# A change to a kernel

A Trainium2 kernel in Tile for eight cores. Each change is traced through the code before it is run; then its result is given, and at the end why.

## The inputs

From the reference program:

~~~python
kernel_name = 'mk_conv_preact_d2_conv_nchw32_r4_3a4aba'
~~~

The reference program's inputs, by name, type and shape, before any split over the cores:

~~~text
x: bfloat16 [8, 32, 128, 128]
L0_conv_weight: bfloat16 [32, 32, 3, 3]
L0_conv_bias: bfloat16 [32]
L1_conv_weight1: bfloat16 [32, 32, 36]
L1_conv_weight2: bfloat16 [32, 32, 36]
~~~

## The kernel

This version passes the check below.

~~~python
from contextlib import ExitStack
import numpy as np
from concourse import mybir
import concourse.bass as bass
from concourse.libnrt import PhysicalAddress, get_dma_mask_from_physical, logical_to_physical_core_id
A = mybir.AluOpType
AF = mybir.ActivationFunctionType
X = mybir.AxisListType.X
BF = mybir.dt.bfloat16
F32 = mybir.dt.float32
F16 = mybir.dt.float16
EPS = 1e-5
TAPS = [
    ((1, 1), [(0, 1.0)]),
    ((1, 2), [(15, 0.0317460335791111), (22, 0.9682539701461792)]),
    ((1, 0), [(18, 0.01587301678955555), (19, 0.01587301678955555), (25, 0.4841269850730896), (26, 0.4841269850730896)]),
    ((2, 1), [(16, 0.007936508394777775), (17, 0.02380952425301075), (23, 0.2420634925365448), (24, 0.726190447807312)]),
    ((0, 1), [(20, 0.02380952425301075), (21, 0.007936508394777775), (27, 0.726190447807312), (28, 0.2420634925365448)]),
]
def input_shard_spec():
    return {}
def _consts():
    k = np.arange(128)
    mg1 = (k[:, None] // 2 == k[None] // 2) / 16.0
    mg2 = ((k[:, None] % 32) // 2 == (k[None] % 32) // 2) / 64.0
    mi2 = (k[:, None] % 32 == k[None] % 32) / 32.0
    return np.concatenate([mg1, mg2, mi2], 1).astype(np.float32)
def kernel(tc, ins, outs):
    nc = tc.nc
    x, w0, b0, w1, w2 = (ins[k] for k in ("x", "L0_conv_weight", "L0_conv_bias", "L1_conv_weight1", "L1_conv_weight2"))
    o = outs[0]
    V, S, G, PE = nc.vector, nc.scalar, nc.gpsimd, nc.tensor
    ET = mybir.EngineType
    cn = nc.inline_tensor(_consts())
    with ExitStack() as es:
        sb = es.enter_context(tc.sbuf_pool(name="sb", bufs=1))
        tp = es.enter_context(tc.sbuf_pool(name="tp", bufs=2))
        t4 = es.enter_context(tc.sbuf_pool(name="t4", bufs=4))
        pc = es.enter_context(tc.tile_pool(name="pc", bufs=8, space=bass.MemoryType.PSUM))
        def T(shape, dt, name):
            return sb.tile(shape, dt, name=name)
        def bank():
            return pc.tile([128, 512], F32, name="pc")
        pid = nc.sync.partition_id()
        prev = (pid + 7) % 8
        nxt = (pid + 1) % 8
        es.enter_context(tc.manual_schedule(engines={ET.PE, ET.DVE, ET.Activation, ET.Pool, ET.SP}))
        wn0 = T([32, 32, 9], BF, "wn0")
        wn = T([64, 32, 36], BF, "wn")
        bn = T([32, 1], BF, "bn")
        cst = T([128, 384], F32, "cst")
        S.dma_start(out=wn0[:], in_=w0.rearrange("o i a b -> o i (a b)"))
        S.dma_start(out=bn[:], in_=b0.rearrange("(o u) -> o u", u=1))
        S.dma_start(out=cst[:], in_=cn[:, :])
        mg1, mg2, mi2 = (cst[:, 128 * i:128 * i + 128] for i in range(3))
        xq = [T([128, 22, 128], BF, f"xq{s}") for s in range(2)]
        xr = [T([128, 4, 8, 128], BF, f"xr{s}") for s in range(2)]
        xvs = [x[4 * s:4 * s + 4].rearrange("b c h w -> (b c) h w") for s in range(2)]
        xps = [x[4 * s:4 * s + 4].rearrange("b c h w -> c b h w") for s in range(2)]
        for s in range(2):
            nc.sync.dma_start(out=xq[s][:, 3:19, :], in_=xvs[s][:, bass.ds(pid * 16, 16), :])
        for s in range(2):
            nc.sync.dma_start(out=xq[s][:, 0:3, :], in_=xvs[s][:, bass.ds(prev * 16 + 13, 3), :])
            nc.sync.dma_start(out=xq[s][:, 19:22, :], in_=xvs[s][:, bass.ds(nxt * 16, 3), :])
            if s == 0:
                nc.sync.dma_start(out=wn[0:32], in_=w1[:, :, :])
                nc.sync.dma_start(out=wn[32:64], in_=w2[:, :, :])
        for s in range(2):
            d, xp = xr[s], xps[s]
            nc.sync.dma_start(out=d[0:32, :, 2:8, :], in_=xp[:, :, bass.ds(pid * 16, 6), :])
            nc.sync.dma_start(out=d[32:64], in_=xp[:, :, bass.ds(pid * 16 + 2, 8), :])
            nc.sync.dma_start(out=d[64:96], in_=xp[:, :, bass.ds(pid * 16 + 6, 8), :])
            nc.sync.dma_start(out=d[96:128, :, 0:6, :], in_=xp[:, :, bass.ds(pid * 16 + 10, 6), :])
            nc.sync.dma_start(out=d[0:32, :, 0:2, :], in_=xp[:, :, bass.ds(prev * 16 + 14, 2), :])
            nc.sync.dma_start(out=d[96:128, :, 6:8, :], in_=xp[:, :, bass.ds(nxt * 16, 2), :])
        epsb = T([128, 1], F32, "epsb")
        G.memset(epsb[:], EPS)
        warm = T([128, 1], F32, "warm")
        S.activation(warm[:], epsb[:], AF.Sqrt)
        ones = T([128, 128], F32, "ones")
        G.memset(ones[:], 1.0)
        ident = T([128, 128], F32, "ident")
        G.affine_select(out=ident[:], in_=ones[:], pattern=[[-1, 128]], base=0, channel_multiplier=1, compare_op=A.is_equal, fill=0.0)
        idb = T([128, 128], BF, "idb")
        G.tensor_copy(idb[:], ident[:])
        idh = T([32, 32], F16, "idh")
        G.tensor_copy(idh[:], ident[0:32, 0:32])
        sel = T([32, 4, 32], F32, "sel")
        G.tensor_copy(sel[:], ident[0:32, 0:32].unsqueeze(1).to_broadcast([32, 4, 32]))
        c1536 = T([128, 1], F32, "c1536")
        G.memset(c1536[:], 1536.0)
        zero = T([128, 64], F32, "zero")
        G.memset(zero[:], 0.0)
        Q = [T([128, 22, 130], F16, f"q{s}") for s in range(2)]
        Y = [T([128, 4, 8, 130], BF, f"y{s}") for s in range(2)]
        C1 = [T([128, 18, 130], BF, f"c1_{s}") for s in range(2)]
        RL = [T([128, 18, 130], BF, f"rl{s}") for s in range(2)]
        C2 = [T([128, 4, 512], BF, f"c2_{s}") for s in range(2)]
        for s in range(2):
            G.memset(Q[s][:, :, 0:130:129], 1536.0)
            G.memset(RL[s][:, :, 0:130:129], 0.0)
        sw1 = T([32, 1], F32, "sw1")
        V.tensor_reduce(out=sw1[:], in_=wn0[:].rearrange("p a b -> p (a b)"), axis=X, op=A.max, apply_absolute_value=True)
        dsw = T([32, 32], F32, "dsw")
        V.tensor_scalar(out=dsw[:], in0=ident[0:32, 0:32], scalar1=sw1[:], scalar2=None, op0=A.mult)
        psw = bank()
        PE.matmul(psw[:, 0:32], ones[0:32, :], dsw[:], start=True, stop=True)
        swb = T([128, 1], F32, "swb")
        V.reduce_max(out=swb[:], in_=psw[:, 0:32], axis=X)
        isw = T([128, 1], F32, "isw")
        V.reciprocal(out=isw[:], in_=swb[:])
        MAG = 12582912.0
        qf = T([32, 9, 32], F32, "qf")
        qn = T([32, 9, 32], F16, "qn")
        V.tensor_scalar(out=isw[:], in0=isw[:], scalar1=127.0, scalar2=None, op0=A.mult)
        V.tensor_scalar(out=qf[:], in0=wn0[:].rearrange("p i t -> p t i"), scalar1=isw[0:32, :], scalar2=MAG, op0=A.mult, op1=A.add)
        V.tensor_scalar(out=qf[:], in0=qf[:], scalar1=-MAG, scalar2=127.0, op0=A.add, op1=A.min)
        G.tensor_scalar(out=qn[:], in0=qf[:], scalar1=-127.0, scalar2=None, op0=A.max)
        pid_g = nc.gpsimd.partition_id()
        mtab = T([128, 2, 8], F32, "mtab")
        G.memset(mtab[:], 1.0)
        G.memset(mtab[:, 0, 0:1], 0.0)
        G.memset(mtab[:, 1, 7:8], 0.0)
        mk = T([128, 2], F32, "mk")
        G.tensor_copy(mk[:], mtab[:, :, bass.ds(pid_g, 1)].rearrange("p a u -> p (a u)"))
        cmk = T([128, 2], F32, "cmk")
        G.tensor_scalar(out=cmk[:], in0=mk[:], scalar1=-1.0, scalar2=1.0, op0=A.mult, op1=A.add)
        st1 = T([128, 2, 4], F32, "st1")
        own = [xq[s][:, 3:19, :].rearrange("p h w -> p (h w)") for s in range(2)]
        for s in range(2):
            f = [tp.tile([128, 1024], BF, name=f"fold{k}") for k in range(2)]
            ops = (A.max, A.min)
            for k in range(2):
                V.tensor_tensor(out=f[k][:], in0=own[s][:, 0:1024], in1=own[s][:, 1024:2048], op=ops[k])
            n = 512
            while n >= 128:
                for k in range(2):
                    V.tensor_tensor(out=f[k][:, 0:n], in0=f[k][:, 0:n], in1=f[k][:, n:2 * n], op=ops[k])
                n //= 2
            V.tensor_reduce(out=st1[:, s, 2:3], in_=f[0][:, 0:128], axis=X, op=A.max)
            V.tensor_reduce(out=st1[:, s, 3:4], in_=f[1][:, 0:128], axis=X, op=A.min)
        V.tensor_scalar(out=st1[:, :, 3], in0=st1[:, :, 3], scalar1=-1.0, scalar2=None, op0=A.mult)
        WL0 = T([128, 9, 32], F16, "WL0")
        WL = [T([128, 5, 32], BF, f"WLd{i}") for i in range(2)]
        def spread(dst, src, row, e, taps):
            p0 = bank()
            for t in range(taps):
                for g in range(4):
                    PE.matmul(p0[32 * g:32 * g + 32, 32 * t:32 * t + 32], src[row:row + 32, t, :], e, start=True, stop=True)
            S.activation(dst[:].rearrange("p t o -> p (t o)"), p0[:, 0:32 * taps], AF.Identity)
        for s in range(2):
            pf = bank()
            for j in range(16):
                PE.matmul(pf[:, 0:128], own[s][:, 128 * j:128 * j + 128], idb[:], start=j == 0, stop=j == 15)
            jk = tp.tile([128, 2048], BF, name="jk")
            S.activation(jk[:], own[s], AF.Square, scale=float(1.0 / np.sqrt(2048.0)), accum_out=st1[:, s, 1:2])
            fs = tp.tile([128, 128], F32, name="fs")
            S.activation(fs[:], pf[:, 0:128], AF.Identity, scale=1.0 / 2048)
            pm1 = bank()
            PE.matmul(pm1[:, 0:1], fs[:], ones[:, 0:1], start=True, stop=True)
            S.activation(st1[:, s, 0:1], pm1[:, 0:1], AF.Identity)
            if s == 0:
                spread(WL0, qn, 0, idh[:], 9)
        al1 = T([128, 8, 2, 4], F32, "al1")
        alg = [T([128, 8, 4, 2], F32, f"alg{s}") for s in range(2)]
        ali = [T([128, 8, 4, 6], F32, f"ali{s}") for s in range(2)]
        alj = [T([128, 8, 4, 2], F32, f"alj{s}") for s in range(2)]
        rb = [T([128, 8, 4, 512], BF, f"rb{s}") for s in range(2)]
        ob = [T([128, 4, 512], BF, f"ob{s}") for s in range(2)]
        bufs = [al1[:]] + [t[:] for l in (alg, ali, alj, rb) for t in l]
        cc = es.enter_context(tc.collective(replica_groups=[list(range(8))], shared_outs=bufs, sems=21))
        sem = list(cc.sems)
        def exch(al, st, k):
            cc.remote_dma_broadcast_einops(al, st, remote_sem=sem[k], repeat="R p f -> S p R f")
            cc.wait_inc(sem[k], 16, acquire=[al])
        def fl(ap):
            return ap.rearrange("p r a b -> p r (a b)")
        exch(fl(al1[:]), st1[:].rearrange("p s k -> p (s k)"), 0)
        acc = T([64, 5, 32], F32, "acc")
        kn = T([64, 5, 32], BF, "kn")
        for n in range(4):
            for t, (_, terms) in enumerate(TAPS):
                if n < len(terms):
                    k, c = terms[n]
                    dst = kn[:, t, :] if n == len(terms) - 1 else acc[:, t, :]
                    if n == 0:
                        V.tensor_scalar(out=dst, in0=wn[:, :, k], scalar1=c, scalar2=None, op0=A.mult)
                    else:
                        V.scalar_tensor_tensor(out=dst, in0=wn[:, :, k], scalar=c, in1=acc[:, t, :], op0=A.mult, op1=A.add)
        bq = T([32, 2], F32, "bq")
        V.reduce_sum(out=bq[:, 1:2], in_=qn[:].rearrange("p t i -> p (t i)"), axis=X)
        G.tensor_scalar(out=bq[:, 1:2], in0=bq[:, 1:2], scalar1=-1536.0, scalar2=None, op0=A.mult)
        G.tensor_copy(bq[:, 0:1], bn[:])
        def moments(pref, mat, al):
            n, k = al.shape[2], al.shape[3]
            pg = bank()
            PE.matmul(pg[:, 0:8 * n * k], mat, al.rearrange("p r s k -> p (r s k)"), start=True, stop=True)
            mm = T([128, n, 2], F32, pref + "mm")
            V.tensor_reduce(out=mm[:], in_=pg[:, 0:8 * n * k].rearrange("p (r s k) -> p s k r", r=8, s=n)[:, :, 0:2, :], axis=X, op=A.add)
            nv = T([128, n], F32, pref + "nv")
            V.tensor_tensor(out=nv[:], in0=mm[:, :, 0], in1=mm[:, :, 0], op=A.mult)
            V.tensor_tensor(out=nv[:], in0=mm[:, :, 1], in1=nv[:], op=A.subtract)
            sd = T([128, n], F32, pref + "sd")
            S.activation(sd[:], nv[:], AF.Sqrt, bias=epsb[:])
            return mm, sd
        def recip(pref, sd, n):
            r = T([128, n], F32, pref + "r")
            V.reciprocal(out=r[:], in_=sd[:])
            return r
        mx = T([128, 2, 2], F32, "mx")
        V.tensor_reduce(out=mx[:], in_=al1[:, :, :, 2:4].rearrange("p r s k -> p s k r"), axis=X, op=A.max)
        mm1, sd1 = moments("g1", mg1, al1[:])
        mean = mm1[:, :, 0]
        va = T([128, 2], F32, "va")
        vb = T([128, 2], F32, "vb")
        nm = T([128, 2], F32, "nm")
        V.tensor_tensor(out=va[:], in0=mx[:, :, 0], in1=mean, op=A.subtract)
        V.tensor_tensor(out=vb[:], in0=mx[:, :, 1], in1=mean, op=A.add)
        V.tensor_scalar(out=nm[:], in0=mean, scalar1=-1.0, scalar2=None, op0=A.mult)
        V.tensor_tensor(out=va[:], in0=va[:], in1=vb[:], op=A.max)
        r1 = recip("g1", sd1, 2)
        vm = T([128, 1], F32, "vm")
        V.tensor_tensor(out=va[:], in0=va[:], in1=r1[:], op=A.mult)
        V.tensor_tensor(out=vm[:], in0=va[:, 0:1], in1=va[:, 1:2], op=A.max)
        dg = T([128, 128], F32, "dg")
        V.tensor_scalar(out=dg[:], in0=ident[:], scalar1=vm[:], scalar2=None, op0=A.mult)
        pd = bank()
        PE.matmul(pd[:, 0:128], ones[:], dg[:], start=True, stop=True)
        sx = T([128, 1], F32, "sx")
        V.reduce_max(out=sx[:], in_=pd[:, 0:128], axis=X)
        isx = T([128, 1], F32, "isx")
        V.reciprocal(out=isx[:], in_=sx[:])
        qa = T([128, 2], F32, "qa")
        V.tensor_scalar(out=qa[:], in0=r1[:], scalar1=isx[:], scalar2=127.0, op0=A.mult, op1=A.mult)
        qb = T([128, 2], F32, "qb")
        for s in range(2):
            V.scalar_tensor_tensor(out=qb[:, s:s + 1], in0=nm[:, s:s + 1], scalar=qa[:, s:s + 1], in1=c1536[:], op0=A.mult, op1=A.add)
        qah = T([128, 2, 2], F32, "qah")
        qbh = T([128, 2, 2], F32, "qbh")
        for e in range(2):
            G.tensor_scalar(out=qah[:, e, :], in0=qa[:], scalar1=mk[:, e:e + 1], scalar2=None, op0=A.mult)
            G.tensor_scalar(out=qbh[:, e, :], in0=qb[:], scalar1=-1536.0, scalar2=mk[:, e:e + 1], op0=A.add, op1=A.mult)
            G.tensor_scalar(out=qbh[:, e, :], in0=qbh[:, e, :], scalar1=1536.0, scalar2=None, op0=A.add)
        pbq = bank()
        PE.matmul(pbq[:, 0:2], sel[:].rearrange("p g c -> p (g c)"), bq[:], start=True, stop=True)
        bqs = T([128, 2], F32, "bqs")
        S.activation(bqs[:], pbq[:, 0:2], AF.Identity)
        sc = T([128, 1], F32, "sc")
        G.tensor_scalar(out=sc[:], in0=sx[:], scalar1=swb[:], scalar2=1.0 / 16129.0, op0=A.mult, op1=A.mult)
        bcor = T([128, 1], F32, "bcor")
        G.tensor_scalar(out=bcor[:], in0=bqs[:, 1:2], scalar1=sc[:], scalar2=bqs[:, 0:1], op0=A.mult, op1=A.add)
        for i in range(2):
            spread(WL[i], kn, 32 * i, idb[32 * i:32 * i + 32, 32 * i:32 * i + 32], 5)
        def quant(s):
            for lo, hi, a, b in ((3, 19, qa[:, s:s + 1], qb[:, s:s + 1]), (0, 3, qah[:, 0, s:s + 1], qbh[:, 0, s:s + 1]), (19, 22, qah[:, 1, s:s + 1], qbh[:, 1, s:s + 1])):
                v = Q[s][:, lo:hi, 1:129]
                V.tensor_scalar(out=v, in0=xq[s][:, lo:hi, :], scalar1=a, scalar2=b, op0=A.mult, op1=A.add)
                V.tensor_scalar(out=v, in0=v, scalar1=1663.0, scalar2=1409.0, op0=A.min, op1=A.max)
        stg = [T([128, 4, 2], F32, f"stg{s}") for s in range(2)]
        bsg = [T([128, 4, 6], F32, f"bsg{s}") for s in range(2)]
        def ex2(st, bs):
            for i in range(4):
                V.bn_aggr(out=st[:, i, :], in_=bs[:, i, :])
            sq = tp.tile([128, 4], F32, name="sq")
            V.tensor_tensor(out=sq[:], in0=st[:, :, 0], in1=st[:, :, 0], op=A.mult)
            V.tensor_tensor(out=st[:, :, 1], in0=st[:, :, 1], in1=sq[:], op=A.add)
        def c0_mm(s, halo):
            p = [bank() for _ in range(4)]
            def taps(lo, hi):
                for t in range(lo, hi):
                    dy, dx = t // 3, t % 3
                    for i in range(4):
                        rows = slice(32 * i, 32 * i + 32)
                        for q in range(4):
                            b = 4 * q + dy
                            if halo:
                                rhs = Q[s][rows, b:b + 8, dx:dx + 128].rearrange("p (a two) w -> p a two w", two=2)[:, 0:4:3]
                            else:
                                rhs = Q[s][rows, b + 2:b + 6, dx:dx + 128]
                            PE.matmul(p[i][32 * q:32 * q + 32, :], WL0[rows, t, :], rhs, start=t == 0, stop=t == 8)
            return p, taps
        def c0_evac(p):
            cv = []
            for i in range(4):
                c = t4.tile([128, 4, 128], BF, name="cv")
                S.activation(c[:].rearrange("p a w -> p (a w)"), p[i][:], AF.Identity, bias=bcor[:], scale=sc[:])
                cv.append(c)
            return cv
        def c0_own(s, cv):
            for i in range(4):
                yo = Y[s][:, i, 2:6, 1:129]
                V.tensor_tensor(out=yo, in0=xr[s][:, i, 2:6, :], in1=cv[i][:], op=A.add)
                V.bn_stats(out=bsg[s][:, i, :], in_=yo)
            ex2(stg[s], bsg[s])
            exch(fl(alg[s][:]), stg[s][:].rearrange("p a b -> p (a b)"), 1 + s)
        def c0_halo(s, cv):
            for i in range(4):
                V.tensor_tensor(out=Y[s][:, i].rearrange("p (a two) w -> p a two w", two=2)[:, 0:4:3, :, 1:129],
                                in0=xr[s][:, i].rearrange("p (a two) w -> p a two w", two=2)[:, 0:4:3],
                                in1=cv[i][:].rearrange("p (a two) w -> p a two w", two=2), op=A.add)
            for e, row in ((0, 1), (1, 6)):
                g = slice(0, 32) if e == 0 else slice(96, 128)
                v = Y[s][g, :, row, 1:129]
                V.tensor_scalar(out=v, in0=v, scalar1=mk[g, e:e + 1], scalar2=None, op0=A.mult)
        W1s = [T([128, 4, 5, 32], BF, f"W1_{s}") for s in range(2)]
        mob = [T([128, 4, 2], BF, f"mob{s}") for s in range(2)]
        def gn2(s):
            mm, sd = moments(f"g2{s}", mg2, alg[s][:])
            G.tensor_tensor(out=Y[s][:, :, :, 0:130:129], in0=zero[:].rearrange("p (i a b) -> p i a b", i=4, b=2),
                            in1=mm[:, :, 0:1].unsqueeze(3).to_broadcast([128, 4, 8, 2]), op=A.add)
            for e in range(2):
                G.tensor_scalar(out=mob[s][:, :, e], in0=mm[:, :, 0], scalar1=cmk[:, e:e + 1], scalar2=None, op0=A.mult)
            r = recip(f"g2{s}", sd, 4)
            for i in range(4):
                if i < 2:
                    V.tensor_scalar(out=W1s[s][:, i], in0=WL[0][:], scalar1=r[:, i:i + 1], scalar2=None, op0=A.mult)
                else:
                    S.activation(W1s[s][:, i], WL[0][:], AF.Identity, scale=r[:, i:i + 1])
        def c1_own(s):
            p = [bank() for _ in range(4)]
            for t, ((dy, dx), _) in enumerate(TAPS):
                for q in range(4):
                    rows = slice(32 * q, 32 * q + 32)
                    for i in range(4):
                        last = t == 4 and q in (1, 2)
                        PE.matmul(p[q][32 * i:32 * i + 32, :], W1s[s][rows, i, t, :], Y[s][rows, i, 1 + dy:5 + dy, dx:dx + 128], start=t == 0, stop=last)
            for i in range(4):
                for q, t, e, c in ((0, 4, 0, 0), (3, 3, 1, 384)):
                    rows = slice(32 * q, 32 * q + 32)
                    PE.matmul(p[q][32 * i:32 * i + 32, c:c + 128], W1s[s][rows, i, t, :], mob[s][rows, i, e:e + 1].to_broadcast([32, 128]), start=False, stop=True)
            return p
        bsi = [T([128, 4, 6], F32, f"bsi{s}") for s in range(2)]
        def c1_post(s, p):
            for q in range(4):
                d = C1[s][:, 1 + 4 * q:5 + 4 * q, 1:129]
                S.activation(d, p[q][:].rearrange("p (a w) -> p a w", w=128), AF.Identity)
                V.bn_stats(out=bsi[s][:, q, :], in_=d)
            exch(fl(ali[s][:]), bsi[s][:].rearrange("p a b -> p (a b)"), 3 + s)
        def c1_halo(s):
            p = [bank() for _ in range(2)]
            for t, ((dy, dx), _) in enumerate(TAPS):
                for e, q, b in ((0, 0, 0), (1, 3, 5)):
                    rows = slice(32 * q, 32 * q + 32)
                    for i in range(4):
                        PE.matmul(p[e][32 * i:32 * i + 32, 0:128], W1s[s][rows, i, t, :], Y[s][rows, i, b + dy, dx:dx + 128], start=t == 0, stop=t == 4)
            for e in range(2):
                S.activation(C1[s][:, 17 * e, 1:129], p[e][:, 0:128], AF.Identity, scale=mk[:, e:e + 1])
        W2a = [T([128, 5, 32], BF, f"W2a{s}") for s in range(2)]
        W2b = [T([128, 5, 32], BF, f"W2b{s}") for s in range(2)]
        moi = [T([128, 2], BF, f"moi{s}") for s in range(2)]
        def in1(s):
            mv = T([128, 2], F32, f"imv{s}")
            V.bn_aggr(out=mv[:], in_=ali[s][:].rearrange("p r a b -> p (r a b)"))
            m = mv[:, 0:1]
            sd = T([128, 1], F32, f"isd{s}")
            S.activation(sd[:], mv[:, 1:2], AF.Sqrt, bias=epsb[:])
            G.tensor_scalar(out=C1[s][:, :, 0:130:129], in0=zero[:, 0:36].rearrange("p (a b) -> p a b", b=2), scalar1=m, scalar2=None, op0=A.add)
            G.tensor_scalar(out=moi[s][:], in0=cmk[:], scalar1=m, scalar2=None, op0=A.mult)
            nmk = T([128, 2], F32, f"nmk{s}")
            G.tensor_scalar(out=nmk[:], in0=mk[:], scalar1=m, scalar2=-1.0, op0=A.mult, op1=A.mult)
            V.tensor_scalar(out=RL[s][:, 1:17, 1:129], in0=C1[s][:, 1:17, 1:129], scalar1=m, scalar2=0.0, op0=A.subtract, op1=A.max)
            r = T([128, 1], F32, f"ir{s}")
            V.reciprocal(out=r[:], in_=sd[:])
            V.tensor_scalar(out=W2a[s][:], in0=WL[1][:], scalar1=r[:], scalar2=0.2, op0=A.mult, op1=A.mult)
            V.tensor_scalar(out=W2b[s][:], in0=WL[1][:], scalar1=r[:], scalar2=0.8, op0=A.mult, op1=A.mult)
            for e in range(2):
                V.tensor_scalar(out=RL[s][:, 17 * e, 1:129], in0=C1[s][:, 17 * e, 1:129], scalar1=nmk[:, e:e + 1], scalar2=0.0, op0=A.add, op1=A.max)
        stj = [T([128, 4, 2], F32, f"stj{s}") for s in range(2)]
        bsj = [T([128, 4, 6], F32, f"bsj{s}") for s in range(2)]
        def c2_mm(s):
            p = [bank() for _ in range(4)]
            n = 0
            for src, w in ((C1[s], W2a[s]), (RL[s], W2b[s])):
                for t, ((dy, dx), _) in enumerate(TAPS):
                    for i in range(4):
                        rows = slice(32 * i, 32 * i + 32)
                        for q in range(4):
                            PE.matmul(p[i][32 * q:32 * q + 32, :], w[rows, t, :], src[rows, 4 * q + dy:4 * q + dy + 4, dx:dx + 128], start=n == 0, stop=n == 9 and q in (1, 2))
                    n += 1
            for i in range(4):
                rows = slice(32 * i, 32 * i + 32)
                for q, t, e, c in ((0, 4, 0, 0), (3, 3, 1, 384)):
                    PE.matmul(p[i][32 * q:32 * q + 32, c:c + 128], W2a[s][rows, t, :], moi[s][rows, e:e + 1].to_broadcast([32, 128]), start=False, stop=True)
            return p
        def c2_post(s, p):
            for i in range(4):
                S.activation(C2[s][:, i, :], p[i][:], AF.Identity)
                V.bn_stats(out=bsj[s][:, i, :], in_=C2[s][:, i, :])
            ex2(stj[s], bsj[s])
            exch(fl(alj[s][:]), stj[s][:].rearrange("p a b -> p (a b)"), 5 + s)
        def in2(s):
            mm, sd = moments(f"i2{s}", mi2, alj[s][:])
            r = recip(f"i2{s}", sd, 4)
            ab = T([128, 3, 4], F32, f"jab{s}")
            V.tensor_scalar(out=ab[:, 0, :], in0=r[:], scalar1=0.8, scalar2=None, op0=A.mult)
            V.scalar_tensor_tensor(out=ab[:, 1, :], in0=mm[:, :, 0], scalar=-0.8, in1=r[:], op0=A.mult, op1=A.mult)
            V.tensor_scalar(out=ab[:, 2, :], in0=r[:], scalar1=0.2, scalar2=None, op0=A.mult)
            for i in range(4):
                rl = t4.tile([128, 512], BF, name="rl2")
                c = C2[s][:, i, :]
                c2 = t4.tile([128, 512], BF, name="c2n")
                S.activation(rl[:], c, AF.Relu, bias=ab[:, 1, i:i + 1], scale=ab[:, 0, i:i + 1])
                V.tensor_scalar(out=c2[:], in0=c, scalar1=mm[:, i, 0:1], scalar2=ab[:, 2, i:i + 1], op0=A.subtract, op1=A.mult)
                c2v = c2[:].rearrange("p (a w) -> p a w", w=128)
                V.tensor_tensor(out=c2v, in0=c2v, in1=Y[s][:, i, 2:6, 1:129], op=A.add)
                V.tensor_tensor(out=ob[s][:, i, :], in0=c2[:], in1=rl[:], op=A.add)
        def gather(s):
            ov = o[4 * s:4 * s + 4].rearrange("i c (r q a) w -> r q c i (a w)", r=8, q=4)
            def store(src, r):
                for q in range(4):
                    nc.sync.dma_start(out=ov[r, q], in_=src[32 * q:32 * q + 32])
            for arm in tc.SwitchCoreId([ET.Pool, ET.SP]):
                lg = arm.logical
                r = lg % 8
                base = lg - r
                dphys = logical_to_physical_core_id(base, arm.node_id_4, trn_type="TRN2")
                pa = PhysicalAddress.from_phys(dphys)
                mask = get_dma_mask_from_physical(arm.pa.phys, dphys)
                if r == 0:
                    store(ob[s][:], 0)
                    for q in range(1, 8):
                        sp = logical_to_physical_core_id(base + q, arm.node_id_4, trn_type="TRN2")
                        tot = bin(get_dma_mask_from_physical(sp, dphys)).count("1")
                        cc.wait_inc(sem[7 + 7 * s + q - 1], tot, acquire=[rb[s][:, q]])
                        store(rb[s][:, q], q)
                else:
                    cc.remote_dma(rb[s][:, r].rearrange("p a b -> p (a b)"), ob[s][:].rearrange("p a b -> p (a b)"), remote_sem=sem[7 + 7 * s + r - 1], pid=pa.pnc, routing_id=pa.rid, dma_engine_mask=mask)
        quant(0)
        pa_, ta = c0_mm(0, False)
        ta(0, 9)
        quant(1)
        cva = c0_evac(pa_)
        ph, th = c0_mm(0, True)
        th(0, 9)
        c0_own(0, cva)
        cvh = c0_evac(ph)
        pb_, tb = c0_mm(1, False)
        tb(0, 9)
        c0_halo(0, cvh)
        cvb = c0_evac(pb_)
        gn2(0)
        pbh, tbh = c0_mm(1, True)
        tbh(0, 5)
        pa1 = c1_own(0)
        tbh(5, 9)
        c0_own(1, cvb)
        c1_post(0, pa1)
        c1_halo(0)
        cvbh = c0_evac(pbh)
        c0_halo(1, cvbh)
        in1(0)
        pa2 = c2_mm(0)
        gn2(1)
        pb1 = c1_own(1)
        c2_post(0, pa2)
        c1_post(1, pb1)
        c1_halo(1)
        in2(0)
        in1(1)
        pb2 = c2_mm(1)
        c2_post(1, pb2)
        in2(1)
        gather(0)
        gather(1)
~~~

## The check

Each version is built for the chip and then run in the instruction-level simulator with its race detector on. The run must end, and the outputs must be finite and agree with the reference within bounds. A version can fail by a data race, a semaphore race, a deadlock, NaN or inf, wrong values, a read of memory that it has not written, or a refusal by the build. The simulator fills memory that was never written with NaN and refuses most reads of bytes that still belong to an earlier tile. Tile gives a tile its slot at its first write; tiles of one tag take their slots in the order in which the code first writes them, while other ready work may be reordered; a deadlock over slots is found when the kernel is built.

## Change 1, to the kernel above

~~~diff
--- before.py
+++ after.py
@@ -22,8 +22,8 @@
 def _consts():
     k = np.arange(128)
     mg1 = (k[:, None] // 2 == k[None] // 2) / 16.0
-    mg2 = ((k[:, None] % 32) // 2 == (k[None] % 32) // 2) / 64.0
-    mi2 = (k[:, None] % 32 == k[None] % 32) / 32.0
+    mg2 = ((k[:, None] % 32) // 2 == (k[None] % 32) // 2) / (64.0 * 512)
+    mi2 = (k[:, None] % 32 == k[None] % 32) / (32.0 * 512)
     return np.concatenate([mg1, mg2, mi2], 1).astype(np.float32)
 def kernel(tc, ins, outs):
     nc = tc.nc
@@ -45,6 +45,15 @@
         prev = (pid + 7) % 8
         nxt = (pid + 1) % 8
         es.enter_context(tc.manual_schedule(engines={ET.PE, ET.DVE, ET.Activation, ET.Pool, ET.SP}))
+        al1 = T([128, 8, 2, 4], F32, "al1")
+        alg = [T([128, 8, 4, 2], F32, f"alg{s}") for s in range(2)]
+        ali = [T([128, 8, 4, 6], F32, f"ali{s}") for s in range(2)]
+        alj = [T([128, 8, 4, 2], F32, f"alj{s}") for s in range(2)]
+        rb = [T([128, 8, 4, 512], BF, f"rb{s}") for s in range(2)]
+        ob = [T([128, 4, 512], BF, f"ob{s}") for s in range(2)]
+        bufs = [al1[:]] + [t[:] for l in (alg, ali, alj, rb) for t in l]
+        cc = es.enter_context(tc.collective(replica_groups=[list(range(8))], shared_outs=bufs, sems=35))
+        sem = list(cc.sems)
         wn0 = T([32, 32, 9], BF, "wn0")
         wn = T([64, 32, 36], BF, "wn")
         bn = T([32, 1], BF, "bn")
@@ -65,14 +74,19 @@
             if s == 0:
                 nc.sync.dma_start(out=wn[0:32], in_=w1[:, :, :])
                 nc.sync.dma_start(out=wn[32:64], in_=w2[:, :, :])
-        for s in range(2):
-            d, xp = xr[s], xps[s]
-            nc.sync.dma_start(out=d[0:32, :, 2:8, :], in_=xp[:, :, bass.ds(pid * 16, 6), :])
-            nc.sync.dma_start(out=d[32:64], in_=xp[:, :, bass.ds(pid * 16 + 2, 8), :])
-            nc.sync.dma_start(out=d[64:96], in_=xp[:, :, bass.ds(pid * 16 + 6, 8), :])
-            nc.sync.dma_start(out=d[96:128, :, 0:6, :], in_=xp[:, :, bass.ds(pid * 16 + 10, 6), :])
-            nc.sync.dma_start(out=d[0:32, :, 0:2, :], in_=xp[:, :, bass.ds(prev * 16 + 14, 2), :])
-            nc.sync.dma_start(out=d[96:128, :, 6:8, :], in_=xp[:, :, bass.ds(nxt * 16, 2), :])
+        def load_xr(after):
+            for s in range(2):
+                d, xp = xr[s], xps[s]
+                for n, (dst, src) in enumerate((
+                        (d[0:32, :, 2:8, :], xp[:, :, bass.ds(pid * 16, 6), :]),
+                        (d[32:64], xp[:, :, bass.ds(pid * 16 + 2, 8), :]),
+                        (d[64:96], xp[:, :, bass.ds(pid * 16 + 6, 8), :]),
+                        (d[96:128, :, 0:6, :], xp[:, :, bass.ds(pid * 16 + 10, 6), :]),
+                        (d[0:32, :, 0:2, :], xp[:, :, bass.ds(prev * 16 + 14, 2), :]),
+                        (d[96:128, :, 6:8, :], xp[:, :, bass.ds(nxt * 16, 2), :]))):
+                    i = nc.sync.dma_start(out=dst, in_=src)
+                    if s == 0 and n == 0:
+                        tc.add_manual_dep(i.ins, after.ins.name, mybir.DependencyInfo(mybir.DependencyClass.Sync, mybir.DependencyReason.DATA), reason="the small exchange goes ahead of these loads")
         epsb = T([128, 1], F32, "epsb")
         G.memset(epsb[:], EPS)
         warm = T([128, 1], F32, "warm")
@@ -125,6 +139,8 @@
         G.tensor_copy(mk[:], mtab[:, :, bass.ds(pid_g, 1)].rearrange("p a u -> p (a u)"))
         cmk = T([128, 2], F32, "cmk")
         G.tensor_scalar(out=cmk[:], in0=mk[:], scalar1=-1.0, scalar2=1.0, op0=A.mult, op1=A.add)
+        cmq = T([128, 2], F32, "cmq")
+        G.tensor_scalar(out=cmq[:], in0=cmk[:], scalar1=1536.0, scalar2=None, op0=A.mult)
         st1 = T([128, 2, 4], F32, "st1")
         own = [xq[s][:, 3:19, :].rearrange("p h w -> p (h w)") for s in range(2)]
         for s in range(2):
@@ -142,6 +158,11 @@
         V.tensor_scalar(out=st1[:, :, 3], in0=st1[:, :, 3], scalar1=-1.0, scalar2=None, op0=A.mult)
         WL0 = T([128, 9, 32], F16, "WL0")
         WL = [T([128, 5, 32], BF, f"WLd{i}") for i in range(2)]
+        junk = T([128, 512], BF, "junk")
+        G.memset(junk[:], 0.0)
+        def warmup(p, n):
+            for _ in range(n):
+                PE.matmul(p[:], junk[:, 0:128], junk[:], start=True, stop=True)
         def spread(dst, src, row, e, taps):
             p0 = bank()
             for t in range(taps):
@@ -161,15 +182,6 @@
             S.activation(st1[:, s, 0:1], pm1[:, 0:1], AF.Identity)
             if s == 0:
                 spread(WL0, qn, 0, idh[:], 9)
-        al1 = T([128, 8, 2, 4], F32, "al1")
-        alg = [T([128, 8, 4, 2], F32, f"alg{s}") for s in range(2)]
-        ali = [T([128, 8, 4, 6], F32, f"ali{s}") for s in range(2)]
-        alj = [T([128, 8, 4, 2], F32, f"alj{s}") for s in range(2)]
-        rb = [T([128, 8, 4, 512], BF, f"rb{s}") for s in range(2)]
-        ob = [T([128, 4, 512], BF, f"ob{s}") for s in range(2)]
-        bufs = [al1[:]] + [t[:] for l in (alg, ali, alj, rb) for t in l]
-        cc = es.enter_context(tc.collective(replica_groups=[list(range(8))], shared_outs=bufs, sems=21))
-        sem = list(cc.sems)
         def exch(al, st, k):
             cc.remote_dma_broadcast_einops(al, st, remote_sem=sem[k], repeat="R p f -> S p R f")
             cc.wait_inc(sem[k], 16, acquire=[al])
@@ -208,7 +220,8 @@
             V.reciprocal(out=r[:], in_=sd[:])
             return r
         mx = T([128, 2, 2], F32, "mx")
-        V.tensor_reduce(out=mx[:], in_=al1[:, :, :, 2:4].rearrange("p r s k -> p s k r"), axis=X, op=A.max)
+        mxi = V.tensor_reduce(out=mx[:], in_=al1[:, :, :, 2:4].rearrange("p r s k -> p s k r"), axis=X, op=A.max)
+        load_xr(mxi)
         mm1, sd1 = moments("g1", mg1, al1[:])
         mean = mm1[:, :, 0]
         va = T([128, 2], F32, "va")
@@ -235,12 +248,6 @@
         qb = T([128, 2], F32, "qb")
         for s in range(2):
             V.scalar_tensor_tensor(out=qb[:, s:s + 1], in0=nm[:, s:s + 1], scalar=qa[:, s:s + 1], in1=c1536[:], op0=A.mult, op1=A.add)
-        qah = T([128, 2, 2], F32, "qah")
-        qbh = T([128, 2, 2], F32, "qbh")
-        for e in range(2):
-            G.tensor_scalar(out=qah[:, e, :], in0=qa[:], scalar1=mk[:, e:e + 1], scalar2=None, op0=A.mult)
-            G.tensor_scalar(out=qbh[:, e, :], in0=qb[:], scalar1=-1536.0, scalar2=mk[:, e:e + 1], op0=A.add, op1=A.mult)
-            G.tensor_scalar(out=qbh[:, e, :], in0=qbh[:, e, :], scalar1=1536.0, scalar2=None, op0=A.add)
         pbq = bank()
         PE.matmul(pbq[:, 0:2], sel[:].rearrange("p g c -> p (g c)"), bq[:], start=True, stop=True)
         bqs = T([128, 2], F32, "bqs")
@@ -252,20 +259,38 @@
         for i in range(2):
             spread(WL[i], kn, 32 * i, idb[32 * i:32 * i + 32, 32 * i:32 * i + 32], 5)
         def quant(s):
-            for lo, hi, a, b in ((3, 19, qa[:, s:s + 1], qb[:, s:s + 1]), (0, 3, qah[:, 0, s:s + 1], qbh[:, 0, s:s + 1]), (19, 22, qah[:, 1, s:s + 1], qbh[:, 1, s:s + 1])):
+            def p1(lo, hi, act):
+                v, i = Q[s][:, lo:hi, 1:129], xq[s][:, lo:hi, :]
+                if act:
+                    S.activation(v, i, AF.Identity, scale=qa[:, s:s + 1], bias=qb[:, s:s + 1])
+                else:
+                    V.tensor_scalar(out=v, in0=i, scalar1=qa[:, s:s + 1], scalar2=qb[:, s:s + 1], op0=A.mult, op1=A.add)
+            def p2(lo, hi):
                 v = Q[s][:, lo:hi, 1:129]
-                V.tensor_scalar(out=v, in0=xq[s][:, lo:hi, :], scalar1=a, scalar2=b, op0=A.mult, op1=A.add)
                 V.tensor_scalar(out=v, in0=v, scalar1=1663.0, scalar2=1409.0, op0=A.min, op1=A.max)
+            def mask(lo, hi, e):
+                v = Q[s][:, lo:hi, 1:129]
+                V.tensor_scalar(out=v, in0=v, scalar1=mk[:, e:e + 1], scalar2=cmq[:, e:e + 1], op0=A.mult, op1=A.add)
+            if s == 0:
+                p1(14, 22, True)
+                p1(0, 14, False)
+                p2(0, 14)
+                mask(0, 3, 0)
+                p2(14, 22)
+                mask(19, 22, 1)
+            else:
+                p1(0, 22, True)
+                p2(0, 22)
+                mask(0, 3, 0)
+                mask(19, 22, 1)
         stg = [T([128, 4, 2], F32, f"stg{s}") for s in range(2)]
-        bsg = [T([128, 4, 6], F32, f"bsg{s}") for s in range(2)]
-        def ex2(st, bs):
-            for i in range(4):
-                V.bn_aggr(out=st[:, i, :], in_=bs[:, i, :])
-            sq = tp.tile([128, 4], F32, name="sq")
-            V.tensor_tensor(out=sq[:], in0=st[:, :, 0], in1=st[:, :, 0], op=A.mult)
-            V.tensor_tensor(out=st[:, :, 1], in0=st[:, :, 1], in1=sq[:], op=A.add)
-        def c0_mm(s, halo):
+        def xbias(s, halo):
+            for i in range(4):
+                v = xr[s][:, i].rearrange("p (a two) w -> p a two w", two=2)[:, 0:4:3] if halo else xr[s][:, i, 2:6, :]
+                G.tensor_scalar(out=v, in0=v, scalar1=bcor[:], scalar2=None, op0=A.add)
+        def c0_mm(s, halo, warm=0):
             p = [bank() for _ in range(4)]
+            warmup(p[0], warm)
             def taps(lo, hi):
                 for t in range(lo, hi):
                     dy, dx = t // 3, t % 3
@@ -279,25 +304,19 @@
                                 rhs = Q[s][rows, b + 2:b + 6, dx:dx + 128]
                             PE.matmul(p[i][32 * q:32 * q + 32, :], WL0[rows, t, :], rhs, start=t == 0, stop=t == 8)
             return p, taps
-        def c0_evac(p):
-            cv = []
-            for i in range(4):
-                c = t4.tile([128, 4, 128], BF, name="cv")
-                S.activation(c[:].rearrange("p a w -> p (a w)"), p[i][:], AF.Identity, bias=bcor[:], scale=sc[:])
-                cv.append(c)
-            return cv
-        def c0_own(s, cv):
-            for i in range(4):
-                yo = Y[s][:, i, 2:6, 1:129]
-                V.tensor_tensor(out=yo, in0=xr[s][:, i, 2:6, :], in1=cv[i][:], op=A.add)
-                V.bn_stats(out=bsg[s][:, i, :], in_=yo)
-            ex2(stg[s], bsg[s])
+        def c0_own(s, p, i):
+            yo = Y[s][:, i, 2:6, 1:129]
+            V.scalar_tensor_tensor(out=yo, in0=p[i][:].rearrange("p (a w) -> p a w", w=128), scalar=sc[:], in1=xr[s][:, i, 2:6, :],
+                                   op0=A.mult, op1=A.add, accum_out=stg[s][:, i, 0:1])
+            jk = t4.tile([128, 4, 128], BF, name="jk4")
+            S.activation(jk[:], yo, AF.Square, accum_out=stg[s][:, i, 1:2])
+        def c0_exch(s):
             exch(fl(alg[s][:]), stg[s][:].rearrange("p a b -> p (a b)"), 1 + s)
-        def c0_halo(s, cv):
-            for i in range(4):
-                V.tensor_tensor(out=Y[s][:, i].rearrange("p (a two) w -> p a two w", two=2)[:, 0:4:3, :, 1:129],
-                                in0=xr[s][:, i].rearrange("p (a two) w -> p a two w", two=2)[:, 0:4:3],
-                                in1=cv[i][:].rearrange("p (a two) w -> p a two w", two=2), op=A.add)
+        def c0_halo(s, p):
+            for i in range(4):
+                for e in range(2):
+                    V.scalar_tensor_tensor(out=Y[s][:, i, 6 * e:6 * e + 2, 1:129], in0=p[i][:, 256 * e:256 * e + 256].rearrange("p (a w) -> p a w", w=128),
+                                           scalar=sc[:], in1=xr[s][:, i, 6 * e:6 * e + 2, :], op0=A.mult, op1=A.add)
             for e, row in ((0, 1), (1, 6)):
                 g = slice(0, 32) if e == 0 else slice(96, 128)
                 v = Y[s][g, :, row, 1:129]
@@ -316,8 +335,9 @@
                     V.tensor_scalar(out=W1s[s][:, i], in0=WL[0][:], scalar1=r[:, i:i + 1], scalar2=None, op0=A.mult)
                 else:
                     S.activation(W1s[s][:, i], WL[0][:], AF.Identity, scale=r[:, i:i + 1])
-        def c1_own(s):
+        def c1_own(s, warm=0):
             p = [bank() for _ in range(4)]
+            warmup(p[0], warm)
             for t, ((dy, dx), _) in enumerate(TAPS):
                 for q in range(4):
                     rows = slice(32 * q, 32 * q + 32)
@@ -366,9 +386,9 @@
             for e in range(2):
                 V.tensor_scalar(out=RL[s][:, 17 * e, 1:129], in0=C1[s][:, 17 * e, 1:129], scalar1=nmk[:, e:e + 1], scalar2=0.0, op0=A.add, op1=A.max)
         stj = [T([128, 4, 2], F32, f"stj{s}") for s in range(2)]
-        bsj = [T([128, 4, 6], F32, f"bsj{s}") for s in range(2)]
-        def c2_mm(s):
+        def c2_mm(s, warm=0):
             p = [bank() for _ in range(4)]
+            warmup(p[0], warm)
             n = 0
             for src, w in ((C1[s], W2a[s]), (RL[s], W2b[s])):
                 for t, ((dy, dx), _) in enumerate(TAPS):
@@ -384,9 +404,9 @@
             return p
         def c2_post(s, p):
             for i in range(4):
-                S.activation(C2[s][:, i, :], p[i][:], AF.Identity)
-                V.bn_stats(out=bsj[s][:, i, :], in_=C2[s][:, i, :])
-            ex2(stj[s], bsj[s])
+                S.activation(C2[s][:, i, :], p[i][:], AF.Identity, accum_out=stj[s][:, i, 0:1])
+                jk = t4.tile([128, 512], BF, name="jk5")
+                V.scalar_tensor_tensor(out=jk[:], in0=C2[s][:, i, :], scalar=1.0, in1=C2[s][:, i, :], op0=A.mult, op1=A.mult, accum_out=stj[s][:, i, 1:2])
             exch(fl(alj[s][:]), stj[s][:].rearrange("p a b -> p (a b)"), 5 + s)
         def in2(s):
             mm, sd = moments(f"i2{s}", mi2, alj[s][:])
@@ -400,7 +420,7 @@
                 c = C2[s][:, i, :]
                 c2 = t4.tile([128, 512], BF, name="c2n")
                 S.activation(rl[:], c, AF.Relu, bias=ab[:, 1, i:i + 1], scale=ab[:, 0, i:i + 1])
-                V.tensor_scalar(out=c2[:], in0=c, scalar1=mm[:, i, 0:1], scalar2=ab[:, 2, i:i + 1], op0=A.subtract, op1=A.mult)
+                (G if i else V).tensor_scalar(out=c2[:], in0=c, scalar1=mm[:, i, 0:1], scalar2=ab[:, 2, i:i + 1], op0=A.subtract, op1=A.mult)
                 c2v = c2[:].rearrange("p (a w) -> p a w", w=128)
                 V.tensor_tensor(out=c2v, in0=c2v, in1=Y[s][:, i, 2:6, 1:129], op=A.add)
                 V.tensor_tensor(out=ob[s][:, i, :], in0=c2[:], in1=rl[:], op=A.add)
@@ -424,41 +444,45 @@
                         cc.wait_inc(sem[7 + 7 * s + q - 1], tot, acquire=[rb[s][:, q]])
                         store(rb[s][:, q], q)
                 else:
-                    cc.remote_dma(rb[s][:, r].rearrange("p a b -> p (a b)"), ob[s][:].rearrange("p a b -> p (a b)"), remote_sem=sem[7 + 7 * s + r - 1], pid=pa.pnc, routing_id=pa.rid, dma_engine_mask=mask)
+                    cc.remote_dma(rb[s][:, r].rearrange("p a b -> p (a b)"), ob[s][:].rearrange("p a b -> p (a b)"), remote_sem=sem[7 + 7 * s + r - 1], pid=pa.pnc, routing_id=pa.rid, dma_engine_mask=mask, local_sem=sem[21 + 7 * s + r - 1])
+        xbias(0, False)
+        xbias(0, True)
+        xbias(1, False)
         quant(0)
-        pa_, ta = c0_mm(0, False)
+        pa_, ta = c0_mm(0, False, warm=5)
         ta(0, 9)
-        quant(1)
-        cva = c0_evac(pa_)
         ph, th = c0_mm(0, True)
         th(0, 9)
-        c0_own(0, cva)
-        cvh = c0_evac(ph)
+        quant(1)
+        for i in range(4):
+            c0_own(0, pa_, i)
+        c0_exch(0)
+        xbias(1, True)
         pb_, tb = c0_mm(1, False)
         tb(0, 9)
-        c0_halo(0, cvh)
-        cvb = c0_evac(pb_)
+        c0_halo(0, ph)
         gn2(0)
-        pbh, tbh = c0_mm(1, True)
-        tbh(0, 5)
-        pa1 = c1_own(0)
-        tbh(5, 9)
-        c0_own(1, cvb)
+        pa1 = c1_own(0, warm=3)
+        for i in range(3):
+            c0_own(1, pb_, i)
         c1_post(0, pa1)
         c1_halo(0)
-        cvbh = c0_evac(pbh)
-        c0_halo(1, cvbh)
+        c0_own(1, pb_, 3)
+        c0_exch(1)
+        pbh, tbh = c0_mm(1, True)
+        tbh(0, 9)
         in1(0)
+        gn2(1)
         pa2 = c2_mm(0)
-        gn2(1)
+        c0_halo(1, pbh)
         pb1 = c1_own(1)
         c2_post(0, pa2)
         c1_post(1, pb1)
+        in2(0)
+        gather(0)
         c1_halo(1)
-        in2(0)
         in1(1)
-        pb2 = c2_mm(1)
+        pb2 = c2_mm(1, warm=3)
         c2_post(1, pb2)
         in2(1)
-        gather(0)
         gather(1)
~~~

### Trace

1. Hunks in order.
 - `_consts`: `mg2` and `mi2` are divided by a further 512.
 - Exchange tiles and the collective move ahead of the loads; `sems` goes 21 to 35.
 - `load_xr(after)` holds the twelve xr loads, the first tied by a manual dependency.
 - `cmq` and `junk` are new; `warmup` writes a PSUM bank.
 - `mxi` names the max reduce; `qah`, `qbh` go.
 - `quant` is split over ScalarE and VectorE, with `mask`.
 - `xbias` edits xr in place; `c0_evac`, tag `cv`, `bsg`, `bsj`, `ex2` go.
 - `c0_own` and `c0_halo` read PSUM directly; tags `jk4`, `jk5` arrive.
 - `c2_post` accumulates sums; part of `in2` goes to Pool.
 - `remote_dma` gains `local_sem`; the main order changes and `gather(0)` comes earlier.

2. Scales. `stg[:, i, 0:1]` now holds a sum over 4 x 128 = 512 values, and column 1 a sum of squares. `mg2` sums 4 quadrants x 2 channels = 8 partitions and `moments` sums 8 ranks: 64 terms of 512, matching `64.0 * 512`. `mi2` sums 4 partitions x 8 ranks = 32, matching. `mg1` still takes means from `st1`, unchanged. Does anything else use mg2 or mi2? Only `gn2` and `in2`, and both producers changed.

3. Accumulators. `accum_out` targets are F32 `[128,1]` slices. In `c2_post` op1 is `mult`; would the accumulator multiply rather than add? The Trainium skill does not say which fold this instruction uses, and no printed line settles it; the written intent is a sum of squares. `c0_own` uses op1 `add`, which is a sum under either reading. This stays as residual risk.

4. Semaphores. Exchanges use 0 to 6; the gather uses 7+7*s+r-1, for s=1, r=7 that is 20; local ones 21+7*s+r-1 run from 21 to 34. 35 suffices, and no index is shared. No printed wait reads 21 to 34, so no printed wait can be met by a wrong increment. Does someone overwrite `ob` while the send reads it? `ob[s]` is written only in `in2(s)`, once. How the collective resets its semaphores at exit is not printed.

5. xr loads. `load_xr(mxi)` is called after the first exchange and before any `xbias` or `c0_own`. Its manual edge joins SP's first load and the VectorE reduce. `mxi` needs only al1 and the load needs only x, so neither direction of the edge closes a cycle through the printed lines. All six slices per s cover `[128,4,8,128]`: partitions 0:32 rows 2:8 and 0:2, 32:64 and 64:96 all, 96:128 rows 0:6 and 6:8. Readers find written bytes.

6. xbias. Own rows 2:6; the halo view has a=4, and `0:4:3` picks pairs 0 and 3, rows 0:2 and 6:8. Each row gets `bcor` once: calls (0,False), (0,True), (1,False), (1,True), the last before `c0_halo(1)`. Operands are SBUF, so Pool is legal. `bcor` is computed earlier on Pool, same partitions per core.

7. quant. s=0: ScalarE fills rows 14:22, VectorE 0:14; p2 and mask cover 0:22. At mk=0, v*0 + 1536 = 1536; at mk=1, v + 0. The old path gave 1536 at the edges too. Clamped values are finite, so the product cannot make NaN. Border columns 0 and 129 keep the memset 1536.

8. c0 evacuation. VectorE takes one PSUM input, p[i], and one SBUF input, xr: within the one-PSUM-input rule. Halo columns 0:256 hold rows 0:2 and 256:512 rows 6:8; `Y[..., 6 * e:6 * e + 2]` matches e=0 and e=1.

9. PSUM slots, eight. pa_ and ph fill all eight. pb_ needs pa_ freed: `c0_own(0, pa_, i)` precedes it. `gn2(0)` needs one of ph: `c0_halo(0, ph)` precedes. Then pb_ 4 + pg 1; pa1's fourth bank needs pg freed by the reduce inside gn2. `c1_halo(0)` takes two banks after three pb_ and four pa1 readers. pbh follows. `gn2(1)` holds pbh 4 + pg 1, pa2 then makes 8 after pg is freed. `c1_own(1)` needs pbh freed: `c0_halo(1, pbh)` is just before. pa2 and pb1 are freed by their posts before `in2(0)`. No bank awaits a reader that stands later in the code.

10. warmup. `p[0]` gets zeros over 128 partitions, `start=True`. The first real matmul in each quadrant also has `start`, which clears that quadrant's bits, so nothing carries over. Does a full-array write meet a row-tile write in one bank? The Trainium skill states that matmuls start and complete in program order; its row-tile hazard names different row tiles of one mode. In p[0] the tiled writes all use rows 0:32. `junk` is memset before use.

11. SBUF space, in bytes per partition.
 - wn0 576, wn 2304, cst 1536, xq 11264, xr 16384, constants 2112: 34176.
 - Q 11440, Y 16640, C1 9360, RL 9360, C2 8192: 89168.
 - qf, qn, WL0, WL 2944: 92112. Exchange tiles 2816, rb 65536, ob 8192: 168656.
 - acc, kn, W1s, W2a/b, dg 5312: 173968. tp 17408: 191376.
 - t4 four tags x 4096 = 16384: 207760. junk 1024: 208784.
 - Small tiles at 32 bytes granularity about 2432, padding 112: 211328.
 Usable is about 208 KiB. It fits with about 1.5 KiB left, a thin margin.

12. Moved order. Exchange 3 now precedes exchange 2; each has its own semaphore, and every core uses the same order. `gn2(1)` writes Y columns 0 and 129, `c0_halo(1)` columns 1:129: disjoint. `c1_own(1)` follows both.

13. gather(0) early. Core 0 waits for rb[0] from ranks 1 to 7; could a rank need core 0's later work first? Their `in2(0)` needs exchange 5, sent in `c2_post(0)`, which stands before `gather(0)` on every core, as do exchanges 2 and 4. Exchange 6 is later everywhere and no rb[0] send depends on it. No cycle.

14. `in2`: Pool takes i = 1 to 3, all operands in SBUF, `c2n` has four slots for four tiles; VectorE adds follow through tracked dependencies. `jk4` and `jk5` are only written, with four slots each rotating in order.

15. Weighing: no line yields a certain fault. The riskiest new access is the in-place edit of xr against its late load, closed by `load_xr(mxi)` preceding every `xbias`. Remaining doubts are the thin space, the accumulator fold and the unwaited `local_sem`. The forecast is that it should pass.

Verdict before the run: it passes the check (chance of passing: 71 in 100).

### Result

The version failed with a semaphore race.

~~~text
concourse.bass_interp.WorkerRaceCondition: Worker process crashed during simulation: 2 (exit code 1), 3 (exit code 1), 5 (exit code 1), 6 (exit code 1), 7 (exit code 1), 8 (exit code 1)
Worker 2 raised bass_rust.SemaphoreRace: Pool (I-24931) clears semaphore 122:collective_21_88 from 16 to 0 but is not ordered after these increments of it, which may then land after it:
Pool (I-1702) (incremented it to 16)
(The other workers' errors are in this exception's `raised`, and on stderr.)
~~~

## Trying a fix

On worker 2, Pool I-24931 clears semaphore 122, collective_21_88, from 16 to 0; nothing orders that after the increment to 16 by Pool I-1702. The 21 is likely the index in `sem`. With `local_sem=sem[21 + 7 * s + r - 1]`, index 21 is s=0, r=1, the first gather's send from rank 1. The change added that argument, but waits are announced only on indices 0 to 20: exchanges 0 to 6, receives 7 to 20. So all fourteen slots, 21 to 34, are cleared without a wait, in both gathers. A repair can announce each local count or stop using those slots. Nothing reads them, and `ob[s]` is never rewritten after its send, so dropping the argument avoids guessing a mask-dependent total. `sems` returns to 21.

~~~diff
--- before.py
+++ after.py
@@ -53,5 +53,5 @@
         ob = [T([128, 4, 512], BF, f"ob{s}") for s in range(2)]
         bufs = [al1[:]] + [t[:] for l in (alg, ali, alj, rb) for t in l]
-        cc = es.enter_context(tc.collective(replica_groups=[list(range(8))], shared_outs=bufs, sems=35))
+        cc = es.enter_context(tc.collective(replica_groups=[list(range(8))], shared_outs=bufs, sems=21))
         sem = list(cc.sems)
         wn0 = T([32, 32, 9], BF, "wn0")
@@ -445,5 +445,5 @@
                         store(rb[s][:, q], q)
                 else:
-                    cc.remote_dma(rb[s][:, r].rearrange("p a b -> p (a b)"), ob[s][:].rearrange("p a b -> p (a b)"), remote_sem=sem[7 + 7 * s + r - 1], pid=pa.pnc, routing_id=pa.rid, dma_engine_mask=mask, local_sem=sem[21 + 7 * s + r - 1])
+                    cc.remote_dma(rb[s][:, r].rearrange("p a b -> p (a b)"), ob[s][:].rearrange("p a b -> p (a b)"), remote_sem=sem[7 + 7 * s + r - 1], pid=pa.pnc, routing_id=pa.rid, dma_engine_mask=mask)
         xbias(0, False)
         xbias(0, True)
~~~

The send takes the form that passed in the kernel before the change, and every remaining index, 0 to 20, has an announced wait. No SBUF space or PSUM bank is added. The early place of `gather(0)` is kept, so that form now runs with later Pool work and exchange 6 behind it. The output comparison may not have been reached, so the two accumulating products and the in-place bias could still hide wrong values. These doubts are modest. Chance of passing: 80 in 100.

The patched version gave wrong values.

~~~text
AssertionError: relative error 7.422189e-02 > 2e-2
assert 0.07422189169907527 < 0.02
~~~

### A second try, on top of the first

The first fault is gone: the semaphore race no longer shows, and wrong values that it hid do, error 0.0742 against 0.02. The likely source is `xbias`. Q carries an offset of 1536, so `bcor` is `bn` minus 1536 times the sum of 288 `qn` integers, scaled by `sc`; it is likely tens of units for some channels. Before the change ScalarE cancelled it in fp32 before rounding to BF. Now `xbias` adds it to `xr` and rounds to BF first: between 16 and 32 the BF step is 0.125, so `x` loses bits before PSUM cancels the offset. An F32 `xr` exceeds the space. Instead Q can drop 1536 after rounding, in `p2`; then its borders and `mask` must give 0, and `bcor` must be only `bn`. Both `xbias` views are then mended.

~~~diff
--- before.py
+++ after.py
@@ -112,5 +112,5 @@
         C2 = [T([128, 4, 512], BF, f"c2_{s}") for s in range(2)]
         for s in range(2):
-            G.memset(Q[s][:, :, 0:130:129], 1536.0)
+            G.memset(Q[s][:, :, 0:130:129], 0.0)
             G.memset(RL[s][:, :, 0:130:129], 0.0)
         sw1 = T([32, 1], F32, "sw1")
@@ -140,6 +140,4 @@
         cmk = T([128, 2], F32, "cmk")
         G.tensor_scalar(out=cmk[:], in0=mk[:], scalar1=-1.0, scalar2=1.0, op0=A.mult, op1=A.add)
-        cmq = T([128, 2], F32, "cmq")
-        G.tensor_scalar(out=cmq[:], in0=cmk[:], scalar1=1536.0, scalar2=None, op0=A.mult)
         st1 = T([128, 2, 4], F32, "st1")
         own = [xq[s][:, 3:19, :].rearrange("p h w -> p (h w)") for s in range(2)]
@@ -256,5 +254,5 @@
         G.tensor_scalar(out=sc[:], in0=sx[:], scalar1=swb[:], scalar2=1.0 / 16129.0, op0=A.mult, op1=A.mult)
         bcor = T([128, 1], F32, "bcor")
-        G.tensor_scalar(out=bcor[:], in0=bqs[:, 1:2], scalar1=sc[:], scalar2=bqs[:, 0:1], op0=A.mult, op1=A.add)
+        G.tensor_copy(bcor[:], bqs[:, 0:1])
         for i in range(2):
             spread(WL[i], kn, 32 * i, idb[32 * i:32 * i + 32, 32 * i:32 * i + 32], 5)
@@ -268,8 +266,8 @@
             def p2(lo, hi):
                 v = Q[s][:, lo:hi, 1:129]
-                V.tensor_scalar(out=v, in0=v, scalar1=1663.0, scalar2=1409.0, op0=A.min, op1=A.max)
+                V.tensor_scalar(out=v, in0=v, scalar1=-1536.0, scalar2=127.0, op0=A.add, op1=A.min)
             def mask(lo, hi, e):
                 v = Q[s][:, lo:hi, 1:129]
-                V.tensor_scalar(out=v, in0=v, scalar1=mk[:, e:e + 1], scalar2=cmq[:, e:e + 1], op0=A.mult, op1=A.add)
+                V.tensor_scalar(out=v, in0=v, scalar1=mk[:, e:e + 1], scalar2=None, op0=A.mult)
             if s == 0:
                 p1(14, 22, True)
~~~

`p1` still rounds to integers at 1536 in F16, and the subtraction in `p2` is exact, so the convolution sums need no large correction and `xr` takes only the small bias. The lower clamp is dropped; `sx` is the largest magnitude over all ranks and both samples, so the quantised values should stay within 127 either way. No space is added. A second source of error, such as an accumulator, remains possible. Chance of passing: 85 in 100.

The patched version passed the check.

The runs confirm that both faults are gone, though not on a chip; no run tested the hunks of the second patch singly. Together the patches cure both. They give up `local_sem` and the lower clamp, formerly `scalar2=1409.0`. `bq[:, 1:2]` is still computed and still goes through the matmul into `bqs[:, 1:2]`, which nothing reads now. It can go only if the matmul and the activation are narrowed to one column as well; otherwise the matmul would read a column that was never written. The second forecast's "both samples" is wrong: each s holds four batch entries.

## Why change 1 failed

The rule for the race: the clear of a semaphore must be ordered after every earlier increment of it. Counts announced through `cc.wait_inc` are waited for at the end of the kernel, and issue on the Pool queue is not completion of the send. Before the change no send had a `local_sem`, and each of the 21 semaphores had its announcement.

On a chip no harm is shown by the printed code or the message.

The rule for the values: a large correction must meet the sum that it cancels before a value that contains it is rounded to BF. It comes from the dtypes in the code: `xr` is BF and `xbias` writes it in place, while PSUM holds F32. Before the change `c0_evac` applied `scale=sc[:]` and `bias=bcor[:]` in one activation on the PSUM sum, and only the small result became BF.

The trace in hindsight. Step 4 went wrong on the race. It wrote "No printed wait reads 21 to 34, so no printed wait can be met by a wrong increment" and treated the missing wait as safety. The same step raised "How the collective resets its semaphores at exit" and stopped there. Step 15 then listed the "unwaited `local_sem`" as a mere doubt, so the place was reached but not judged. Listing who increments and who announces each index would have shown it.

Step 6 missed the wrong values. It checked that "Each row gets `bcor` once" and that Pool may touch the operands, but asked neither how large `bcor` is nor which dtype receives it. Step 7 had the offset of 1536 in hand. Following it into `bq`, `bcor` and then `xr` would have shown the rounding.

The space sum of step 11 and the scales of step 2 hold on recount. The patched version keeps the in-place edit of `xr`, with only the small bias in it.

To carry over. When a change gives a send a new semaphore such as `local_sem`, find the `cc.wait_inc` that announces its count. A semaphore that is incremented and never waited for still races with the clear, unless something else orders the increment before it. When a change moves a correction such as `bcor` to another operand, compare its size with the rounding step of that operand's dtype.
